# A change to a kernel

A Trainium2 kernel in raw Bass. Each change is traced through the code before it is run; then its result is given, and at the end why.

## The inputs

From the reference program:

~~~python
kernel_name = 'mk_prb_d1_jaxref_r8_855086'
_drawn_inputs = setup_inputs
def setup_inputs(seed: int=0):
    np.random.seed(seed)
    _w = jnp.asarray
    def _L0_attn_setup():
        import jax, jax.numpy as jnp
        import numpy as np
        DIM = 128
        NUM_HEADS = 16
        key = jax.random.key(seed)
        k_x, k_qw, k_qb, k_pw, k_pb = jax.random.split(key, 5)
        x = jax.random.normal(k_x, (2, 256, DIM), dtype=jnp.float32)
        s = 1.0 / np.sqrt(DIM)
        qkv_w = jax.random.uniform(k_qw, (3 * DIM, DIM), minval=-s, maxval=s, dtype=jnp.float32)
        qkv_b = jax.random.uniform(k_qb, (3 * DIM,), minval=-s, maxval=s, dtype=jnp.float32)
        proj_w = jax.random.uniform(k_pw, (DIM, DIM), minval=-s, maxval=s, dtype=jnp.float32)
        proj_b = jax.random.uniform(k_pb, (DIM,), minval=-s, maxval=s, dtype=jnp.float32)
        return {'x': x, 'qkv_w': qkv_w, 'qkv_b': qkv_b, 'proj_w': proj_w, 'proj_b': proj_b}
    _L0_attn_in = _L0_attn_setup()
    def _L0_ffn_setup():
        import jax, jax.numpy as jnp
        import numpy as np
        B, T, D, H, E, TOPK = (2, 256, 128, 512, 8, 2)
        def sq_relu(x):
            return jnp.square(jax.nn.relu(x))
        key = jax.random.key(seed)
        ks = jax.random.split(key, 6)
        s = 0.02
        return {'x': jax.random.normal(ks[0], (B, T, D), dtype=jnp.float32), 'W_router': jax.random.normal(ks[1], (D, E), dtype=jnp.float32) * s, 'W_up': jax.random.normal(ks[2], (E, D, H), dtype=jnp.float32) * s, 'W_down': jax.random.normal(ks[3], (E, H, D), dtype=jnp.float32) * s, 'W_sh_up': jax.random.normal(ks[4], (D, H), dtype=jnp.float32) * s, 'W_sh_down': jax.random.normal(ks[5], (H, D), dtype=jnp.float32) * s}
    _L0_ffn_in = _L0_ffn_setup()
    _d = {'L0_attn_x': _L0_attn_in['x'], 'L0_attn_qkv_w': _L0_attn_in['qkv_w'], 'L0_attn_qkv_b': _L0_attn_in['qkv_b'], 'L0_attn_proj_w': _L0_attn_in['proj_w'], 'L0_attn_proj_b': _L0_attn_in['proj_b'], 'L0_ffn_W_router': _L0_ffn_in['W_router'], 'L0_ffn_W_up': _L0_ffn_in['W_up'], 'L0_ffn_W_down': _L0_ffn_in['W_down'], 'L0_ffn_W_sh_up': _L0_ffn_in['W_sh_up'], 'L0_ffn_W_sh_down': _L0_ffn_in['W_sh_down']}
    _x0 = _d['L0_attn_x']
    _d['L0_attn_x'] = jax.random.normal(jax.random.fold_in(jax.random.key(seed), 1), (16, 256, 128), dtype=_x0.dtype)
    del _x0
    return _d
def setup_inputs(seed=0):
    import zlib
    import numpy as np
    out = dict(_drawn_inputs(seed))
    spreads = {}
    factors = {'L0_ffn_W_router': 3.229, 'L0_ffn_W_up': 3.105, 'L0_ffn_W_down': 2.84}
    for name, (base, spread) in spreads.items():
        noise = np.random.default_rng([zlib.crc32(name.encode()), seed]).standard_normal(out[name].shape)
        drawn = base * np.exp(spread * noise) if base else spread * noise
        out[name] = jnp.asarray(drawn.astype(out[name].dtype))
    for name, factor in factors.items():
        out[name] = (out[name] * factor).astype(out[name].dtype)
    return out
~~~

## The kernel

This version passes the check below. Parts that the changes do not touch are left out, as marked.

~~~python
from contextlib import ExitStack
import concourse.bass as bass
from concourse import mybir
F32 = mybir.dt.float32
F32R = mybir.dt.float32r
I32 = mybir.dt.int32
ALU = mybir.AluOpType
ACT = mybir.ActivationFunctionType
AX_X = mybir.AxisListType.X
P = 128
B, T, D = 16, 256, 128
NH, HD = 16, 8
QUADS, LANES = 4, 4
TT = T // P
TILES = B * TT
E, H = 8, 512
# ... lines 17 to 21 left out
VW = 32
ONE = 2 * HD
CHUNK = 4
CHUNKS = TILES // CHUNK
# ... lines 26 to 29 left out
PAIRS = TILES + E - 1
NT = 2 * PAIRS
LATE = FFNS - 4
ROUTED_AT = 9
TURN = {(-2, 3): 1, (-2, 5): 2, (-1, 0): 3, (-1, 2): 4, (-1, 4): 5, (-1, 6): 6, (-1, 7): 7}
# ... lines 35 to 40 stand in the diff
EARLY = 1
ADDED = [(b, j) for b in range(ROUTED_AT + 1, ROUTED_AT + 5) for j in (1, 4, 7)] + [(B - 2, 2), (B - 1, 1)]
ADD = {s: c for c, s in enumerate(ADDED)}
# ... lines 44 to 46 left out
WIDE = 256
FILL = {(-2, 3): 22, (-1, 0): 16}
def build(nc, x, wqkvT, bqkv, wprojT, bproj, w_router, w_up, w_down, w_sup, w_sdown, slots, results, out):
    with ExitStack() as ctx:
        tagged = nc.dram_tensor("tagged", (NT * P, ROW), F32, kind="Internal").ap()
        answers = nc.dram_tensor("answers", (W * P + NT * P, D), F32, kind="Internal").ap()
        def sb(name, shape, dt=F32):
            return ctx.enter_context(nc.sbuf_tensor(name, shape, dt))
        def bank(name, n=1):
            return ctx.enter_context(nc.psum_tensor(name, [P, 512 * n], F32))
        def sem(name):
            return ctx.enter_context(nc.semaphore(name))
        X = sb("X", [P, TILES, ROW])
        xT_hi = sb("xT_hi", [P, B * T], F32R)
        xT_lo = sb("xT_lo", [P, B * T], F32R)
        up_hi = sb("up_hi", [P, H], F32R)
        up_lo = sb("up_lo", [P, H], F32R)
        block_w = sb("block_w", [P, 4, H])
        block_hi = sb("block_hi", [P, 2, H], F32R)
        block_lo = sb("block_lo", [P, 2, H], F32R)
        block_relu = sb("block_relu", [P, 2, 2 * T])
        down_w = sb("down_w", [P, FFNS, HC, D])
        w_hi = sb("w_hi", [P, E + 3 * D], F32R)
        w_lo = sb("w_lo", [P, E + 3 * D], F32R)
        wv_hi, wv_lo = (w[:, E:E + D] for w in (w_hi, w_lo))
        wqk_hi, wqk_lo = (w[:, E + D:].rearrange("p (n d) -> p n d", n=2) for w in (w_hi, w_lo))
        wproj = sb("wproj", [P, D])
        wrouter = sb("wrouter", [P, E])
        ident = sb("ident", [P, P])
        bias = sb("bias", [P, 2])
        bias_rows = sb("bias_rows", [P, 2 * D])
# ... lines 78 to 92 left out
        pair_hi = sb("pair_hi", [P, 2, P], F32R)
        pair_lo = sb("pair_lo", [P, 2, P], F32R)
# ... lines 95 to 102 stand in the diff
        k_bands = sb("k_bands", [P, BANDS, QUADS, T], F32R)
        v_ones = sb("v_ones", [P, 2, TT, NH * VW])
        probs = sb("probs", [P, 4, 1024])
        maxes = sb("maxes", [P, 2, TT, LANES, 2])
        max_rows = sb("max_rows", [8, 2, T], F32R)
        out_raw = sb("out_raw", [P, 2, T])
        recips = sb("recips", [P, 2, 2 * TT * LANES])
# ... lines 110 to 118 stand in the diff
        xs = [a.rearrange("p (k d) -> p k d", d=ROW) for a in
# ... lines 120 to 127 stand in the diff
            return down_w[:, LATE:].rearrange("p e c d -> p (e c d)")[:, k * w:k * w + w].rearrange("p (t e) -> p t e", e=E)
        sbank = bank("sbank", 2)
        tbank = bank("tbank", 2)
        obank = bank("obank")
        pbank = bank("pbank")
        wbank = bank("wbank")
        fbank = bank("fbank")
# ... lines 135 to 147 left out
        v_ones_set = sem("v_ones_set")
# ... lines 149 to 153 left out
        bias_ready = sem("bias_ready")
# ... lines 155 to 160 left out
        pooled_ready = sem("pooled_ready")
        chunk_turned = sem("chunk_turned")
# ... lines 163 to 168 stand in the diff
        expert_starts_ready = sem("expert_starts_ready")
        selectors_ready = sem("selectors_ready")
        same_ready = sem("same_ready")
        later_ready = sem("later_ready")
        tile_sums_done = sem("tile_sums_done")
        tile_sums_kept = sem("tile_sums_kept")
        counts_kept = sem("counts_kept")
        chosen_ready = sem("chosen_ready")
# ... lines 177 to 191 left out
        result_ready = sem("result_ready")
# ... lines 193 to 198 left out
        resid_biased = sem("resid_biased")
        qk_projected = sem("qk_projected")
# ... lines 201 to 207 stand in the diff
        relu_ready = sem("relu_ready")
        hidden0_ready = sem("hidden0_ready")
        hidden1_ready = sem("hidden1_ready")
        batch_projected = sem("batch_projected")
# ... lines 212 to 219 left out
        values_done = sem("values_done")
# ... lines 221 to 229 left out
        def wait(eng, s, n):
            if n > 0:
                eng.wait_ge(s, n)
# ... lines 233 to 254 left out
        def _(sp):
# ... lines 256 to 265 left out
            sp.dma_start(rawsh, w_sup).then_inc(shared_up_loaded, 16)
            tokens(3, 20, 26)
            tokens(4, 26, 32)
            sp.dma_start(down_w[:, 0], w_sdown.rearrange("(c p) d -> p c d", p=P)).then_inc(shared_down_loaded, 16)
            rows_of = wprojT.rearrange("(n g q d) c -> n q g d c", n=2, g=2, q=LANES)
            for n in range(2):
                for q in range(LANES):
                    for g in range(2):
                        to = 64 * n + 16 * q + HD * g
                        sp.dma_start(wproj[to:to + HD], rows_of[n, q, g]).then_inc(weights_loaded[4], 16)
            sp.wait_ge(bands_set, 2)
            def residual(b):
                sp.dma_start(resid[:, b % 2, :].rearrange("p (t d) -> p t d", t=TT),
                             xv[:, b * TT:b * TT + TT, :]).then_inc(resid_loaded[b % 2], 16)
            def place(c, dst, src, part):
# ... lines 281 to 287 stand in the diff
                place(c, q_bands, part_hi[:, r, 0, :], 0)
# ... lines 289 to 295 stand in the diff
                sp.wait_ge(max_rows_ready, 2 * c + n + 1)
                sp.dma_start(q_bands[TOP::32, c % BANDS, 2 * n:2 * n + 2, :].bitcast(F32),
                             max_rows[:, n, :].bitcast(F32)).then_inc(maxes_placed[n], 16)
            def store(c):
                if c < LAST:
                    sp.wait_ge(batch_final, c + 1)
                else:
                    sp.wait_ge(late_final, c - LAST + 1)
                sp.dma_start(ov[:, c * TT:c * TT + TT, :], X[:, c * TT:c * TT + TT, 0:D]).then_inc(stored, 16)
            def gather(c):
                wait(sp, batch_final, c - RING + 1)
                rows_ = answers[0:W * P, :].rearrange("(p w) d -> p w d", w=W)
                sp.dma_start(gathered[:, c % RING], rows_[:, c * 2 * TT:(c + 1) * 2 * TT, :]).then_inc(rows_gathered[c % RING], 16)
# ... lines 309 to 336 left out
            def routed():
# ... lines 338 to 353 left out
                sp.wait_ge(batch_added, ROUTED_AT)
# ... lines 355 to 363 left out
            for b in ITERATIONS:
                body(b)
                if b in (1, 2, 4, 5):
                    if b == 4:
                        sp.wait_ge(places_ready, 2)
# ... lines 369 to 374 stand in the diff
                    routed()
            for c in range(LAST + 1, B):
                store(c)
            sp.wait_ge(stored, 16 * B)
        @block.gpsimd
        def _(pool):
            nc.gpsimd.memset(ident[:], 0.0).then_inc(ident_ready, 1)
# ... lines 382 to 385 left out
            nc.gpsimd.memset(v_ones[:], 0.0).then_inc(v_ones_set, 1)
# ... lines 387 to 395 stand in the diff
                nc.gpsimd.iota(tags[:], pattern=[[1, 2], [2, TILES]], base=-W * P, channel_multiplier=W,
# ... lines 397 to 399 left out
                nc.gpsimd.iota(block_index[:], pattern=[[1, PAIRS]], base=0, channel_multiplier=0,
                               allow_small_or_imprecise_dtypes=True).then_inc(selectors_ready, 1)
            def add_bias(b):
                pool.wait_ge(resid_loaded[b % 2], 16 * (b // 2 + 1))
                x2 = resid[:, b % 2, :].rearrange("p (t d) -> p t d", t=TT)
                nc.gpsimd.tensor_tensor(x2, x2, bias_rows[:, D:].unsqueeze(1).to_broadcast([P, TT, D]),
                                        ALU.add).then_inc(resid_biased, 1)
# ... lines 407 to 446 left out
            def split(src):
                nc.gpsimd.tensor_copy(up_hi[:], src).then_inc(up_hi_ready, 1)
                pool.wait_ge(up_hi_ready, 1)
                nc.gpsimd.tensor_tensor(up_lo[:], src, up_hi[:].bitcast(F32), ALU.subtract).then_inc(up_lo_ready, 1)
# ... lines 451 to 460 left out
            for h in range(2):
# ... lines 462 to 469 stand in the diff
                ins.then_inc(pool_link, 1)
                pool.wait_ge(pool_link, links[0])
            def place():
# ... lines 473 to 476 left out
                for k in range(2):
# ... lines 478 to 482 left out
                    nc.gpsimd.tensor_tensor(tags[:, k, :], tags[:, k, :], chosen_rows[:, 2, :], ALU.subtract).then_inc(tags_set, 1)
                    pool.wait_ge(places_ready, k + 1)
# ... lines 485 to 491 stand in the diff
                    add_bias(b)
                if b == FIRST[0]:
# ... lines 494 to 505 stand in the diff
                    for p in range(-1, PAIRS + 1):
                        routed_step(p)
        @block.scalar
        def _(act):
            def high_part(c):
                act.wait_ge(chunk_turned, c + 1)
                nc.scalar.activation(xT_hi[:, 512 * c:512 * c + 512], t_half[c % 2], ACT.Copy).then_inc(xT_hi_ready, 1)
# ... lines 513 to 515 left out
            def standardise(c):
                for t in range(CHUNK * c, CHUNK * c + CHUNK):
                    ins = nc.scalar.activation(X[:, t, 0:D], X[:, t, 0:D], ACT.Identity, bias=norms[:, 2, t:t + 1],
                                               scale=norms[:, 1, t:t + 1])
# ... lines 520 to 536 left out
            nc.scalar.activation(bias_rows[:], wbank[:, 128:384], ACT.Copy).then_inc(bias_ready, 1)
            act.wait_ge(bias_ready, 1)
            def after(b):
                if b == -2:
# ... lines 541 to 544 left out
                    act.dma_start(dst[:, 0:4 * some].rearrange("p (n w) -> p n w", w=some),
                                  src.unsqueeze(1).to_broadcast([P, 4, some])).then_inc(slots_zeroed, 16)
# ... lines 547 to 570 stand in the diff
                nc.scalar.activation(out_raw[:, n], obank[:, n * T:n * T + T], ACT.Copy).then_inc(out_kept, 1)
            def keep_maxima(c, n):
                act.wait_ge(maxes_turned, 2 * c + n + 1)
                wait(act, maxes_placed[n], 16 * c)
                a = T * (1 - n)
                nc.scalar.activation(max_rows[:, n, :], wbank[0:8, a:a + T], ACT.Copy).then_inc(max_rows_ready, 1)
            def keep_attn_T(c, with_maxima):
# ... lines 578 to 580 left out
                wait(act, batch_projected, c)
# ... lines 582 to 600 stand in the diff
                    if A:
                        act.wait_ge(scores_T_done, b * SLOTS + j + 1)
                        wait(act, values_done, b * QUADS + j // 2 - 1)
                        nc.scalar.activation(probs[:, j % 4, :], tbank[:], ACT.Exp, scale=SCALE).then_inc(exps_ready, 1)
                    if j == 0 and A:
# ... lines 606 to 618 stand in the diff
                        keep_output(b, 0)
                    if j == 4 and F:
                        keep_attn_T(b - 1, N)
                    if j == 4 and N:
# ... lines 623 to 628 stand in the diff
                    act.wait_ge(s, n)
            def step(p, i, c):
                if has(p + 1):
                    act.wait_ge(block_w_loaded[(c + 1) % 4], i * 16 + ((c + 1) // 4 + 1) * 16)
                    wait_any(block_up_done, p * 2)
                    nc.scalar.activation(block_hi[:, (c + 1) % 2, :], block_w[:, (c + 1) % 4, :], ACT.Copy).then_inc(block_hi_ready, 1)
                if has(p):
                    for k in range(2):
                        act.wait_ge(block_up_done, p * 2 + (k + 1))
                        wait_any(block_squared, p * 2 + (k - 1))
                        nc.scalar.activation(block_relu[:, k, :], (t_half, (wbank[:], fbank[:]))[c % 2][k], ACT.Relu).then_inc(block_relu_ready, 1)
                if has(p + 1):
                    act.wait_ge(pair_turned, p + 2)
                    nc.scalar.activation(pair_hi[:].rearrange("p k d -> p (k d)"), s_half[0][:, 0:2 * P],
                                         ACT.Copy).then_inc(pair_hi_ready, 1)
                if has(p - 1):
# ... lines 645 to 647 left out
                    nc.scalar.activation(ys[:, 2 * r:2 * r + 2, :].rearrange("p k d -> p (k d)"), pbank[:, 0:2 * D],
                                         ACT.Copy).then_inc(result_ready, 1)
            for b in ITERATIONS:
# ... lines 651 to 656 stand in the diff
            chain = [0]
# ... lines 658 to 661 left out
            def statistics(t0, t1):
# ... lines 663 to 670 left out
                nc.vector.tensor_scalar(norms[:, 0, t0:t1], mean_var[:, t0:t1, 1], EPS, None, ALU.add).then_inc(variances_ready, 1)
# ... lines 672 to 687 left out
            def low_part(c):
                dve.wait_ge(xT_hi_ready, c + 1)
                cols = slice(512 * c, 512 * c + 512)
# ... lines 691 to 736 left out
            def choose(j):
# ... lines 738 to 743 left out
                def first(k):
                    link(nc.vector.tensor_reduce(chosen_rows[:, 2, :], work, AX_X, ALU.max))
                    link(nc.vector.tensor_tensor(table(1 + k), work, bc(chosen_rows[:, 2, :]), ALU.is_equal))
# ... lines 747 to 753 stand in the diff
                    best(0, p)
                if j == 3:
                    first(0)
                if j == 4:
                    link(nc.vector.scalar_tensor_tensor(out=rest, in0=table(1), scalar=-2.0, in1=p, op0=ALU.mult, op1=ALU.add))
                if j == 5:
# ... lines 760 to 766 stand in the diff
                if j == 8:
                    link(nc.vector.tensor_scalar(chosen_rows[:, 2, :], chosen_rows[:, 2, :], 1e-6, None, ALU.add))
# ... lines 769 to 773 left out
            def place(j):
# ... lines 775 to 782 left out
                if j == 1:
# ... lines 784 to 787 left out
                    nc.vector.tensor_scalar(tile_counts[:, 4, 1:E], ends[:, 0:E - 1], float(2 * P), None, ALU.mult).then_inc(expert_starts_ready, 1)
# ... lines 789 to 791 left out
                if j >= 2:
                    for e in ((0, 1, 2), (3, 4), (5, 6))[j - 2]:
                        link(nc.vector.scalar_tensor_tensor(out=block_expert[:], in0=block_index[:], scalar=ends[0:1, e:e + 1],
                                                            in1=block_expert[:], op0=ALU.is_ge, op1=ALU.add))
# ... lines 796 to 809 stand in the diff
                wait(dve, maxes_turned, 2 * (c - 1) + g // 2 + 1)
                nc.vector.tensor_reduce(maxes[:, g // 2, :, 2 * pair:2 * pair + 2, g % 2].rearrange("p t q -> p q t"),
                                        sbank[:].rearrange("p (q t k) -> p q t k", q=2, t=TT), AX_X, ALU.max,
                                        negate=True).then_inc(maxes_ready, 1)
# ... lines 814 to 832 stand in the diff
                m = wbank[:, 0:TT * P].rearrange("p (t q c) -> p t q c", t=TT, q=LANES)
                nc.vector.reciprocal(recips[:, n, :].rearrange("p (t q g) -> p t q g", t=TT, q=LANES), m[:, :, :, ONE::HD]).then_inc(recips_ready, 1)
# ... lines 835 to 842 left out
            def add_batch(c):
                dve.wait_ge(batch_projected, c + 1)
# ... lines 845 to 869 left out
            def body(b):
                F, A, N, Q = has_end(b), has_values(b), has_maxima(b), has_projections(b)
                for j in range(SLOTS):
# ... lines 873 to 882 left out
                    if (b, j) in FINAL:
# ... lines 884 to 899 stand in the diff
                        add_batch(b - 1)
# ... lines 901 to 903 left out
            def step(p, i, c):
                if has(p + 1):
                    dve.wait_ge(block_hi_ready, p + 2)
                    nc.vector.tensor_tensor(block_lo[:, (c + 1) % 2, :], block_w[:, (c + 1) % 4, :],
                                            block_hi[:, (c + 1) % 2, :].bitcast(F32), ALU.subtract).then_inc(block_lo_ready, 1)
# ... lines 909 to 930 left out
        def _(pe):
            def three(o, lh, ll, rh, rl):
                nc.tensor.matmul(o, lh, rl, start=True, stop=False)
                nc.tensor.matmul(o, ll, rh, start=False, stop=False)
                return nc.tensor.matmul(o, lh, rh, start=False, stop=True)
            def transposed(c):
# ... lines 937 to 940 left out
                else:
                    pe.wait_ge(pooled_ready, c + 1 - (CHUNKS - POOLED))
                wait(pe, xT_lo_ready, c - 1)
                for t in range(CHUNK):
                    ins = nc.tensor.transpose(t_half[c % 2][:, t * P:t * P + P], X[:, CHUNK * c + t, 0:D], ident[:])
                ins.then_inc(chunk_turned, 1)
# ... lines 947 to 959 stand in the diff
            for qk in range(2):
                a = 1024 + D * qk
# ... lines 962 to 964 left out
            fill(6)
# ... lines 966 to 1009 stand in the diff
                    if c == 0:
                        pe.wait_ge(counts_kept, 1)
                else:
                    pe.wait_ge(relu_ready, 2 * c + 1)
# ... lines 1014 to 1017 left out
            def down_and_project(c, t):
                pe.wait_ge(hidden0_ready, c + 1)
                pe.wait_ge(hidden1_ready, c + 1)
# ... lines 1021 to 1058 left out
                ins.then_inc(attn_turned, 1)
            def values(c, g):
# ... lines 1061 to 1066 stand in the diff
                for kt in range(TT):
                    for q in range(LANES):
# ... lines 1069 to 1072 left out
                ins.then_inc(values_done, 1)
            def scores(b, j):
                N, A = has_maxima(b), has_values(b)
# ... lines 1076 to 1103 left out
            def body(b):
                F, A, N, Q = has_end(b), has_values(b), has_maxima(b), has_projections(b)
                for j in range(SLOTS):
                    if b == -1 and j == 0:
                        pe.wait_ge(v_ones_set, 2)
                        pe.wait_ge(weights_loaded[4], 16 * NH)
# ... lines 1110 to 1113 left out
                    if j == 0:
                        if A:
                            wait(pe, attn_ready, 2 * b - 1)
# ... lines 1117 to 1119 left out
                        if F:
                            values(b - 1, 3)
# ... lines 1122 to 1129 stand in the diff
                            up(b - 1, 0)
                        if b == B - 1:
# ... lines 1132 to 1143 left out
                    if j == 3:
                        if F and A:
# ... lines 1146 to 1153 stand in the diff
                        if N:
                            if b == 0:
# ... lines 1156 to 1163 left out
                    if j == 6 and A:
# ... lines 1165 to 1167 left out
                            pe.wait_ge(max_rows_ready, 2 * b + 3)
                        turn(b, 0)
# ... lines 1170 to 1176 stand in the diff
                        route(ROUTE[b, j])
            def wait_any(s, n):
# ... lines 1179 to 1182 left out
            def step(p, i, c):
# ... lines 1184 to 1199 left out
                if has(p - 1):
                    wait_any(result_ready, p - 1)
# ... lines 1202 to 1208 left out
                if has(p + 1):
                    pe.reg_load(experts[(c - 1) % 2], block_down[0:1, bass.ds(p + 1, 1)])
# ... lines 1211 to 1218 stand in the diff
                pe.wait_ge(block_expert_ready, 2)
                pe.wait_ge(down_loaded, 16 * E)
                steps(step, pe)
            for b in ITERATIONS:
                body(b)
                if b == -1:
                    pe.wait_ge(xT_lo_ready, CHUNKS)
# ... lines 1226 to 1246 left out
~~~

## The check

Each version is built for the chip and then run in the instruction-level simulator with its race detector on. The run must end, and the outputs must be finite and agree with the reference within bounds. A version can fail by a data race, a semaphore race, a deadlock, NaN or inf, wrong values, a read of memory that it has not written, or a refusal by the build. The simulator fills memory that was never written with NaN and refuses most reads of bytes that still belong to an earlier tile.

## Change 1, to the kernel above

~~~diff
--- before.py
+++ after.py
@@ -35,6 +35,8 @@
 ROUTE = {(-2, 2): 0, (-1, 1): 1, (-1, 3): 2, (-1, 4): 3, (-1, 5): 4, (-1, 7): 5, (0, 0): 6, (0, 1): 7}
 CHOOSE = {(0, 3): (0, 1), (0, 4): (2,), (0, 5): (3,), (0, 6): (4,), (0, 7): (5,), (1, 0): (6,), (3, 0): (7,), (3, 3): (8,), (3, 5): (9,), (3, 6): (10,)}
 PLACE = {(1, 2): 0, (1, 3): 1, (2, 2): 2, (3, 2): 3, (4, 2): 4}
+PROJECT = {(c - 2, 1) if c < 3 else (0, 3): (c, (0, 1)) for c in range(4)}
+PROJECT.update({(c - 3, 1 + 2 * qk): (c, (qk,)) for c in range(4, B) for qk in range(2)})
 FIRST = (1, 6)
 W = 2 * TILES
 ROW = D + 1
@@ -95,8 +97,12 @@
         gathered = sb("gathered", [P, RING, 2 * TT, D])
         resid = sb("resid", [P, 2, TT * D])
         early = sb("early", [P, EARLY, TT * D])
-        later = sb("later", [P, 2, TILES * E])
+        later = sb("later", [P, 2, TILES * E], F32R)
         same = sb("same", [P, E])
+        same_once = sb("same_once", [P, E], F32R)
+        sel = sb("sel", [P, 2, P], F32R)
+        chosen = sb("chosen", [P, TILES, E], F32R)
+        tile_sums = sb("tile_sums", [P, 2, P], F32R)
         part_hi = sb("part_hi", [P, 2, 2, T], F32R)
         part_lo = sb("part_lo", [P, 2, 2, T], F32R)
         q_bands = sb("q_bands", [P, BANDS, QUADS, T], F32R)
@@ -110,9 +116,10 @@
         attn = sb("attn", [P, TT, D])
         attn_T = sb("attn_T", [P, T])
         relu_T = sb("relu_T", [P, 2 * T])
+        relu_T1 = sb("relu_T1", [P, 2 * T])
         hidden_T = sb("hidden_T", [P, HC, T])
+        v_late = sb("v_late", [P, B - 10, TT * (E + D)])
         rows = probs[0:1].rearrange("p a b -> p (a b)")
-        sel = gathered[:, 0, 0:2, :]
         rawsh = out_raw[:].rearrange("p n t -> p (n t)")
         wst = gathered[:, 1].rearrange("p a d -> p (a d)")[:, 0:3 * D]
         homes = gathered[:, 1:3].rearrange("p r a d -> p (r a d)")
@@ -120,8 +127,16 @@
               (homes[:, 0:2 * ROW], homes[:, 2 * ROW:4 * ROW], homes[:, 4 * ROW:6 * ROW], relu_T[:, 0:2 * ROW])]
         hr = probs[:, 0:2].rearrange("p r (c m) -> p r c m", c=HC)
         ys = gathered[:, 0]
+        def v_home(c):
+            w = TT * (E + D)
+            if c < 7:
+                a = block_w[:].rearrange("p r h -> p (r h)")[:, c * w:c * w + w]
+            elif c < 10:
+                a = block_relu[:].rearrange("p r h -> p (r h)")[:, (c - 7) * w:(c - 6) * w]
+            else:
+                a = v_late[:, c - 10, :]
+            return a.rearrange("p (t w) -> p t w", t=TT)
         last_hidden = block_w[:].rearrange("p r (c m) -> p (r c) m", m=T)[:, 0:HC]
-        tile_sums = gathered[:, 0, 2:4, :]
         counts = down_w[:, LATE:].rearrange("p e c d -> p (e c d)")[:, 6 * TILES * E:7 * TILES * E + E]
         def table(k):
             w = TILES * E
@@ -163,6 +178,7 @@
         xT_hi_ready = sem("xT_hi_ready")
         xT_lo_ready = sem("xT_lo_ready")
         logits_ready = sem("logits_ready")
+        v_kept = sem("v_kept")
         exp_logits_ready = sem("exp_logits_ready")
         dve_link = sem("dve_link")
         pool_link = sem("pool_link")
@@ -201,7 +217,6 @@
         qk_hi_ready = sem("qk_hi_ready")
         qk_lo_ready = sem("qk_lo_ready")
         bands_placed = [sem("bands_placed0"), sem("bands_placed1")]
-        v_projected = sem("v_projected")
         v_ready = sem("v_ready")
         attn_turned = sem("attn_turned")
         attn_T_ready = sem("attn_T_ready")
@@ -281,7 +296,7 @@
                 sp.dma_start(dst[part::4, c % BANDS, :, :].bitcast(F32), src.bitcast(F32)).then_inc(bands_placed[c % 2], 16)
             def bands(c):
                 r = c % 2
-                sp.wait_ge(qk_hi_ready, c + 1)
+                sp.wait_ge(qk_hi_ready, 2 * c + 2)
                 if c == 1:
                     sp.wait_ge(slots_zeroed, 32)
                 wait(sp, scores_T_done, (c - BANDS + 1) * SLOTS)
@@ -289,7 +304,7 @@
                 place(c, q_bands, part_hi[:, r, 0, :], 2)
                 place(c, k_bands, part_hi[:, r, 1, :], 0)
                 place(c, k_bands, part_hi[:, r, 1, :], 1)
-                sp.wait_ge(qk_lo_ready, c + 1)
+                sp.wait_ge(qk_lo_ready, 2 * c + 2)
                 place(c, q_bands, part_lo[:, r, 0, :], 1)
                 place(c, k_bands, part_lo[:, r, 1, :], 2)
             def maxima(c, n):
@@ -369,6 +384,7 @@
                     for e in {1: range(2), 2: range(2, 4), 4: range(4, 6), 5: range(6, 8)}[b]:
                         sp.dma_start(down_w[:, e + 1], w_down[e].rearrange("(c p) d -> p c d", p=P)).then_inc(down_loaded, 16)
                 if b == 6:
+                    sp.wait_ge(v_ready, 7)
                     for q in range(4):
                         load_w(q, q)
                 if b == ROUTED_AT:
@@ -387,9 +403,9 @@
             pool.wait_ge(v_ones_set, 1)
             nc.gpsimd.memset(v_ones[:].rearrange("p r t (h c) -> p (r t h) c", c=VW)[:, :, ONE:ONE + 1], 1.0).then_inc(v_ones_set, 1)
             def selectors():
-                nc.gpsimd.memset(sel, 1.0).then_inc(selectors_ready, 1)
+                nc.gpsimd.memset(sel[:].bitcast(F32), 1.0).then_inc(selectors_ready, 1)
                 pool.wait_ge(selectors_ready, 1)
-                nc.gpsimd.affine_select(out=sel[:, 0, :], in_=sel[:, 0, :], compare_op=ALU.is_gt, fill=0.0, base=0,
+                nc.gpsimd.affine_select(out=sel[:, 0, :], in_=sel[:, 0, :].bitcast(F32), compare_op=ALU.is_gt, fill=0.0, base=0,
                                         pattern=[[1, P]], channel_multiplier=-1).then_inc(selectors_ready, 1)
                 nc.gpsimd.iota(tile_starts[:], pattern=[[2 * P, TILES]], base=0, channel_multiplier=0,
                                allow_small_or_imprecise_dtypes=True).then_inc(selectors_ready, 1)
@@ -462,8 +478,9 @@
                 nc.gpsimd.tensor_copy(later[:, h, 0:TILES * E].rearrange("p (t e) -> p t e", e=E),
                                       same[:].unsqueeze(1).to_broadcast([P, TILES, E])).then_inc(later_ready, 1)
                 pool.wait_ge(later_ready, 2 * h + 1)
-                nc.gpsimd.affine_select(out=later[:, h, 0:TILES * E], in_=later[:, h, 0:TILES * E], compare_op=ALU.is_gt, fill=0.0,
+                nc.gpsimd.affine_select(out=later[:, h, 0:TILES * E], in_=later[:, h, 0:TILES * E].bitcast(F32), compare_op=ALU.is_gt, fill=0.0,
                                         base=-P * h, pattern=[[1, TILES * E]], channel_multiplier=-1).then_inc(later_ready, 1)
+            nc.gpsimd.tensor_copy(same_once[:], same[:]).then_inc(later_ready, 1)
             links = [0]
             def link(ins):
                 links[0] += 1
@@ -485,7 +502,22 @@
                     pool.wait_ge(tags_set, k + 3)
                 nc.gpsimd.tensor_copy(X[:, :, D:ROW], tags[:, 0, :].unsqueeze(2)).then_inc(tags_set, 1)
                 pool.wait_ge(tags_set, 5)
+            def hidden0(c):
+                pool.wait_ge(relu_ready, 2 * c + 1)
+                wait(pool, batch_projected, c)
+                nc.gpsimd.tensor_tensor(hidden_T[:, 0:2, :].rearrange("p c m -> p (c m)"), relu_T[:], relu_T[:],
+                                        ALU.mult).then_inc(hidden0_ready, 1)
+            def keep_values(c):
+                pool.wait_ge(v_kept, c + 1)
+                wait(pool, values_done, (c - 1) * QUADS)
+                nc.gpsimd.tensor_tensor(
+                    v_ones[:, c % 2, :, :].rearrange("p t (h c) -> p t h c", c=VW)[:, :, :, 0:HD],
+                    v_home(c)[:, :, E:].rearrange("p t (h d) -> p t h d", d=HD),
+                    bias_rows[:, 0:D].rearrange("p (h d) -> p h d", d=HD).unsqueeze(1).to_broadcast([P, TT, NH, HD]),
+                    ALU.add).then_inc(v_ready, 1)
             pool.wait_ge(bias_ready, 1)
+            pool.wait_ge(v_ones_set, 2)
+            keep_values(0)
             sent = 0
             for b in range(B):
                 if b < 2:
@@ -494,12 +526,16 @@
                     place()
                     pool.wait_ge(slots_zeroed, 32)
                 for j in range(SLOTS):
-                    if b > 1 and j == 3:
-                        add_bias(b)
                     if (b, j) >= FIRST and sent < 2 * TILES:
                         after_scores(b, j)
                         dispatch(sent)
                         sent += 1
+                    if b > 0 and j == 3:
+                        hidden0(b - 1)
+                    if b > 1 and j == 5:
+                        add_bias(b)
+                    if b + 1 < B and j == 6:
+                        keep_values(b + 1)
                     if (b, j) in ADD:
                         add_rows(ADD[b, j])
                 if b == ROUTED_AT:
@@ -547,24 +583,29 @@
                     act.dma_start(dst[:, 4 * some:], src[:, 0:all_ - 4 * some]).then_inc(slots_zeroed, 16)
             def routing(b, j):
                 if (b, j) == (0, 2):
-                    act.wait_ge(logits_ready, CHUNKS)
-                    nc.scalar.activation(table(0).rearrange("p t e -> p (t e)"), fbank[:, 0:TILES * E], ACT.Exp,
-                                         scale=-1.0).then_inc(exp_logits_ready, 1)
-                    act.wait_ge(exp_logits_ready, 1)
+                    act.wait_ge(v_kept, B)
+                    for c0, c1, a in ((0, 7, block_w), (7, 10, block_relu), (10, B, v_late)):
+                        n = (c1 - c0) * TT
+                        a = a[:].rearrange("p r h -> p (r h)")[:, 0:n * (E + D)].rearrange("p (t w) -> p t w", t=n)
+                        nc.scalar.activation(table(0)[:, c0 * TT:c1 * TT, :], a[:, :, 0:E], ACT.Exp, scale=-1.0).then_inc(exp_logits_ready, 1)
+                    act.wait_ge(exp_logits_ready, 3)
                     nc.scalar.activation(table(0), table(0), ACT.Identity, bias=1.0).then_inc(exp_logits_ready, 1)
                 if (b, j) == (1, 0):
                     act.wait_ge(tile_sums_done, 1)
-                    nc.scalar.activation(tile_sums.rearrange("p h d -> p (h d)"), fbank[:, 0:2 * P], ACT.Copy).then_inc(tile_sums_kept, 1)
+                    nc.scalar.activation(tile_sums[:].rearrange("p h d -> p (h d)"), fbank[:, 0:2 * P], ACT.Copy).then_inc(tile_sums_kept, 1)
                 if (b, j) == (1, 1):
                     act.wait_ge(counted, 1)
                     nc.scalar.activation(counts, fbank[:, 0:TILES * E + E], ACT.Copy).then_inc(counts_kept, 1)
-            def high_qk(c):
-                act.wait_ge(qk_projected, c + 1)
+            def keep_route(c):
+                for h, b in enumerate((fbank, obank)):
+                    act.wait_ge(logits_ready, 2 * c + h + 1)
+                    nc.scalar.activation(v_home(2 * c + h), b[:].rearrange("p (t w) -> p t w", t=TT)[:, :, 0:E + D],
+                                         ACT.Copy).then_inc(v_kept, 1)
+            def high_qk(c, qk):
+                act.wait_ge(qk_projected, 2 * c + 2)
                 wait(act, bands_placed[c % 2], 96 * (c // 2))
-                for qk in range(2):
-                    ins = nc.scalar.activation(part_hi[:, c % 2, qk, :], pbank[:, qk * T:qk * T + T], ACT.Identity,
-                                               bias=bias[:, qk:qk + 1])
-                ins.then_inc(qk_hi_ready, 1)
+                nc.scalar.activation(part_hi[:, c % 2, qk, :], pbank[:, qk * T:qk * T + T], ACT.Identity,
+                                     bias=bias[:, qk:qk + 1]).then_inc(qk_hi_ready, 1)
             def keep_output(c, n):
                 act.wait_ge(values_done, c * QUADS + 2 * n + 2)
                 wait(act, out_turned, 2 * (c - 1) + n + 1)
@@ -582,19 +623,12 @@
                 nc.scalar.activation(attn_T[:], wbank[:, 0:T], ACT.Copy).then_inc(attn_T_ready, 1)
             def relu(c, n):
                 act.wait_ge(up_done, 2 * c + n + 1)
-                if n == 0:
-                    wait(act, hidden1_ready, c)
-                else:
-                    act.wait_ge(hidden0_ready, c + 1)
-                nc.scalar.activation(relu_T[:], fbank[:], ACT.Relu).then_inc(relu_ready, 1)
+                wait(act, (hidden0_ready, hidden1_ready)[n], c)
+                nc.scalar.activation((relu_T, relu_T1)[n][:], fbank[:], ACT.Relu).then_inc(relu_ready, 1)
             def last_relu(n):
                 act.wait_ge(last_up_done, n + 1)
                 nc.scalar.activation(last_hidden[:, 2 * n:2 * n + 2, :].rearrange("p c m -> p (c m)"), s_half[n],
                                      ACT.Relu).then_inc(last_relu_ready, 1)
-            def square(c):
-                act.wait_ge(relu_ready, 2 * c + 1)
-                wait(act, batch_projected, c)
-                nc.scalar.activation(hidden_T[:, 0:2, :].rearrange("p c m -> p (c m)"), relu_T[:], ACT.Square).then_inc(hidden0_ready, 1)
             def body(b):
                 F, A, N, Q = has_end(b), has_values(b), has_maxima(b), has_projections(b)
                 for j in range(SLOTS):
@@ -606,13 +640,15 @@
                         keep_maxima(b, 1)
                     if j == 1 and F:
                         keep_output(b - 1, 1)
-                    if j == 1 and Q:
-                        high_qk(b + 2)
+                    if j == 1 and b < 1:
+                        for qk in range(2):
+                            high_qk(b + 2, qk)
+                    if j in (5, 6) and (b, 3) in PROJECT:
+                        high_qk(b + 3, j - 5)
                     if j in (1, 3) and b == B - 1:
                         last_relu(j // 2)
                     if j == 2 and F and A:
                         relu(b - 1, 0)
-                        square(b - 1)
                     if j == 3 and F and A:
                         relu(b - 1, 1)
                     if j == 5 and A:
@@ -623,6 +659,8 @@
                         keep_maxima(b + 1, 0)
                     if (b, j) in TURN:
                         prepare(TURN[b, j])
+                    if (b, j) in ROUTE:
+                        keep_route(ROUTE[b, j])
                     routing(b, j)
             def wait_any(s, n):
                 if not isinstance(n, int) or n > 0:
@@ -651,6 +689,7 @@
                 body(b)
                 after(b)
                 if b == ROUTED_AT:
+                    act.wait_ge(v_ready, 10)
                     steps(step, act)
         @block.vector
         def _(dve):
@@ -747,7 +786,7 @@
                 if j == 0:
                     for e in range(E):
                         nc.vector.memset(rank[:, e:e + 1], float(E - e))
-                    dve.wait_ge(exp_logits_ready, 2)
+                    dve.wait_ge(exp_logits_ready, 4)
                 if j == 1:
                     link(nc.vector.reciprocal(p, p))
                 if j == 2:
@@ -760,7 +799,7 @@
                     best(1, rest)
                 if j == 6:
                     first(1)
-                    nc.vector.tensor_tensor(table(5), table(1), table(2), ALU.add).then_inc(chosen_ready, 1)
+                    nc.vector.tensor_tensor(chosen[:], table(1), table(2), ALU.add).then_inc(chosen_ready, 1)
                 if j == 7:
                     dve.wait_ge(places_ready, 2)
                     link(nc.vector.tensor_tensor(chosen_rows[:, 2, :], chosen_rows[:, 0, :], chosen_rows[:, 1, :], ALU.add))
@@ -796,14 +835,12 @@
                 if j == 4:
                     nc.vector.tensor_scalar(block_down[:], block_expert[:], 1.0, float(H), ALU.add, ALU.mult).then_inc(block_expert_ready, 1)
                     nc.vector.tensor_scalar(block_up[:], block_expert[:], float(P), None, ALU.mult).then_inc(block_expert_ready, 1)
-            def low_qk(c):
-                dve.wait_ge(qk_hi_ready, c + 1)
+            def low_qk(c, qk):
+                dve.wait_ge(qk_hi_ready, 2 * c + 2)
                 dve.wait_ge(bias_ready, 1)
-                for qk in range(2):
-                    ins = nc.vector.scalar_tensor_tensor(
-                        out=part_lo[:, c % 2, qk, :], in0=pbank[:, qk * T:qk * T + T], scalar=bias[:, qk:qk + 1],
-                        in1=part_hi[:, c % 2, qk, :].bitcast(F32), op0=ALU.add, op1=ALU.subtract)
-                ins.then_inc(qk_lo_ready, 1)
+                nc.vector.scalar_tensor_tensor(
+                    out=part_lo[:, c % 2, qk, :], in0=pbank[:, qk * T:qk * T + T], scalar=bias[:, qk:qk + 1],
+                    in1=part_hi[:, c % 2, qk, :].bitcast(F32), op0=ALU.add, op1=ALU.subtract).then_inc(qk_lo_ready, 1)
             def row_maxima(c, j):
                 g, pair = j // 2, j % 2
                 dve.wait_ge(scores_done, c * SLOTS + j + 1)
@@ -814,19 +851,12 @@
             def hidden1(c):
                 dve.wait_ge(relu_ready, 2 * c + 2)
                 wait(dve, batch_projected, c)
-                nc.vector.tensor_tensor(hidden_T[:, 2:4, :].rearrange("p c m -> p (c m)"), relu_T[:], relu_T[:],
+                nc.vector.tensor_tensor(hidden_T[:, 2:4, :].rearrange("p c m -> p (c m)"), relu_T1[:], relu_T1[:],
                                         ALU.mult).then_inc(hidden1_ready, 1)
             def last_squares(n):
                 o = last_hidden[:, 2 * n:2 * n + 2, :].rearrange("p c m -> p (c m)")
                 dve.wait_ge(last_relu_ready, n + 1)
                 nc.vector.tensor_tensor(o, o, o, ALU.mult).then_inc(last_squared, 1)
-            def keep_values(c):
-                dve.wait_ge(v_projected, c + 1)
-                nc.vector.tensor_tensor(
-                    v_ones[:, c % 2, :, :].rearrange("p t (h c) -> p t h c", c=VW)[:, :, :, 0:HD],
-                    pbank[:, 0:2 * D].rearrange("p (t h d) -> p t h d", t=TT, d=HD),
-                    bias_rows[:, 0:D].rearrange("p (h d) -> p h d", d=HD).unsqueeze(1).to_broadcast([P, TT, NH, HD]),
-                    ALU.add).then_inc(v_ready, 1)
             def normalise(c, n):
                 dve.wait_ge(out_turned, 2 * c + n + 1)
                 wait(dve, attn_turned, c)
@@ -884,16 +914,21 @@
                         first_expert(FINAL[b, j])
                     if divmod(b * SLOTS + j - 1, SLOTS) in FINAL:
                         second_expert(FINAL[divmod(b * SLOTS + j - 1, SLOTS)])
-                    if j == 2 and Q:
-                        low_qk(b + 2)
+                    if j == 2 and b < 1:
+                        for qk in range(2):
+                            low_qk(b + 2, qk)
+                    if j == 0 and b > 0 and Q and b != ROUTED_AT + 1:
+                        for qk in range(2):
+                            low_qk(b + 2, qk)
+                    if j == 7 and b == ROUTED_AT:
+                        for qk in range(2):
+                            low_qk(b + 3, qk)
                     if j == 3 and F:
                         normalise(b - 1, 1)
                     if j in (2, 4) and b == B - 1:
                         last_squares(j // 2 - 1)
                     if j == 4 and F and A:
                         hidden1(b - 1)
-                    if j == 5 and N:
-                        keep_values(b + 1)
                     if j == 6 and A:
                         normalise(b, 0)
                     if j == 7 and F:
@@ -947,13 +982,16 @@
             def route(c):
                 pe.wait_ge(wrouter_split, 1)
                 pe.wait_ge(xT_lo_ready, c + 1)
-                for t in range(CHUNK * c, CHUNK * c + CHUNK):
-                    cols = slice(t * P, t * P + P)
-                    ins = three(fbank[:, t * E:t * E + WIDE], xT_hi[:, cols], xT_lo[:, cols], w_hi[:, 0:WIDE], w_lo[:, 0:WIDE])
-                ins.then_inc(logits_ready, 1)
-            def fill(n):
+                for h, b in enumerate((fbank, obank)):
+                    wait(pe, v_kept, 2 * c + h - 1)
+                    for t in range(TT):
+                        a = (2 * c + h) * T + t * P
+                        cols = slice(a, a + P)
+                        ins = three(b[:, t * WIDE:t * WIDE + WIDE], xT_hi[:, cols], xT_lo[:, cols], w_hi[:, 0:WIDE], w_lo[:, 0:WIDE])
+                    ins.then_inc(logits_ready, 1)
+            def fill(n, to=obank):
                 for _ in range(n):
-                    nc.tensor.matmul(obank[:, 0:P], ident[:], ident[:], start=True, stop=True)
+                    nc.tensor.matmul(to[:, 0:P], ident[:], ident[:], start=True, stop=True)
             pe.wait_ge(ident_ready, 2)
             fill(11)
             pe.wait_ge(bias_spread, 1)
@@ -966,44 +1004,33 @@
             transposed(0)
             fill(7)
             pe.wait_ge(wqk_split, 1)
-            chosen = table(5).rearrange("p t e -> p (t e)")
+            all_chosen = chosen[:].rearrange("p t e -> p (t e)")
             def sum_tiles():
                 pe.wait_ge(chosen_ready, 1)
                 pe.wait_ge(selectors_ready, 4)
                 for h in range(2):
-                    ins = nc.tensor.matmul(fbank[:, h * P:h * P + P], chosen[:, h * P:h * P + P], sel[:, 1, :], start=True, stop=True)
+                    ins = nc.tensor.matmul(fbank[:, h * P:h * P + P], all_chosen[:, h * P:h * P + P], sel[:, 1, :], start=True, stop=True)
                 ins.then_inc(tile_sums_done, 1)
             def count():
                 pe.wait_ge(tile_sums_kept, 1)
-                pe.wait_ge(later_ready, 4)
+                pe.wait_ge(later_ready, 5)
                 n = TILES * E
-                nc.tensor.matmul(fbank[:, 0:n], sel[:, 0, :], chosen, start=True, stop=False)
+                nc.tensor.matmul(fbank[:, 0:n], sel[:, 0, :], all_chosen, start=True, stop=False)
                 for h in range(2):
                     nc.tensor.matmul(fbank[:, 0:n], tile_sums[:, h, :], later[:, h, 0:n], start=False, stop=h == 1)
                 for h in range(2):
-                    ins = nc.tensor.matmul(fbank[:, n:n + E], tile_sums[:, h, :], same[:], start=h == 0, stop=h == 1)
+                    ins = nc.tensor.matmul(fbank[:, n:n + E], tile_sums[:, h, :], same_once[:], start=h == 0, stop=h == 1)
                 ins.then_inc(counted, 1)
             def tokens_T(c):
                 cols = slice(c * T, c * T + T)
                 return xT_hi[:, cols], xT_lo[:, cols]
-            def project(c):
+            def project(c, parts):
                 pe.wait_ge(xT_lo_ready, c // 2 + 1)
-                wait(pe, v_ready, c - 1)
-                if c == ROUTED_AT + 3:
-                    pe.wait_ge(result_ready, PAIRS)
-                for qk in range(2):
-                    ins = three(pbank[:, qk * T:qk * T + T], wqk_hi[:, qk, :], wqk_lo[:, qk, :], *tokens_T(c))
-                ins.then_inc(qk_projected, 1)
-            def project_values(c):
-                if c + 1 < B:
-                    pe.wait_ge(qk_lo_ready, c + 2)
-                else:
-                    pe.wait_ge(v_ready, c)
-                h, l = tokens_T(c)
-                for t in range(TT):
-                    s = slice(t * P, t * P + P)
-                    ins = three(pbank[:, t * D:t * D + D], h[:, s], l[:, s], wv_hi, wv_lo)
-                ins.then_inc(v_projected, 1)
+                for qk in parts:
+                    wait(pe, qk_lo_ready, 2 * c)
+                    if c == ROUTED_AT + 4:
+                        pe.wait_ge(result_ready, PAIRS)
+                    three(pbank[:, qk * T:qk * T + T], wqk_hi[:, qk, :], wqk_lo[:, qk, :], *tokens_T(c)).then_inc(qk_projected, 1)
             def up(c, n):
                 if n == 0:
                     wait(pe, batch_added, c)
@@ -1061,6 +1088,8 @@
                 pe.wait_ge(exps_ready, c * SLOTS + 2 * g + 2)
                 if g == 0:
                     pe.wait_ge(v_ready, c + 1)
+                    if c == 0:
+                        pe.wait_ge(v_kept, B)
                     wait(pe, out_kept, 2 * c)
                 if g == 2:
                     pe.wait_ge(out_kept, 2 * c + 1)
@@ -1122,8 +1151,8 @@
                         if b == 1:
                             sum_tiles()
                     if j == 1:
-                        if Q:
-                            project(b + 2)
+                        if (b, j) in PROJECT:
+                            project(*PROJECT[b, j])
                         if b == 1:
                             count()
                         if F and A:
@@ -1146,8 +1175,8 @@
                             up(b - 1, 1)
                         if b == B - 1:
                             last_up(1)
-                        if N:
-                            project_values(b + 1)
+                        if (b, j) in PROJECT:
+                            project(*PROJECT[b, j])
                     if j == 4:
                         if F:
                             turn_attn(b - 1)
@@ -1170,7 +1199,9 @@
                         values(b, 2)
                     if j == 7 and F and A:
                         down_and_project(b - 1, 1)
-                    fill(FILL.get((b, j), 0))
+                    if (b, j) in FILL:
+                        pe.wait_ge(bias_ready, 1)
+                        fill(FILL[b, j], wbank)
                     if (b, j) in TURN:
                         transposed(TURN[b, j])
                     if (b, j) in ROUTE:
@@ -1211,8 +1242,7 @@
             def routed():
                 pe.wait_ge(maxes_ready, (ROUTED_AT + 2) * SLOTS)
                 pe.wait_ge(exps_ready, (ROUTED_AT + 1) * SLOTS)
-                pe.wait_ge(qk_lo_ready, ROUTED_AT + 3)
-                pe.wait_ge(v_ready, ROUTED_AT + 2)
+                pe.wait_ge(qk_lo_ready, 2 * (ROUTED_AT + 4))
                 pe.wait_ge(attn_ready, 2 * ROUTED_AT + 1)
                 pe.wait_ge(max_rows_ready, 2 * ROUTED_AT + 3)
                 pe.wait_ge(batch_added, ROUTED_AT)
~~~

### Trace

1. The diff, in order.
- `PROJECT` schedules q/k projections: c=0,1,2 at (-2,1), (-1,1), (0,1); c=3 at (0,3); c≥4 split over (c-3,1) and (c-3,3).
- New SBUF tensors: `same_once`, `sel`, `chosen`, `tile_sums`, `relu_T1`, `v_late`; `later` becomes F32R.
- `v_home(c)` puts batch c in `block_w`, `block_relu` or `v_late`.
- `v_kept` is added and `v_projected` goes. `qk_projected`, `qk_hi_ready` and `qk_lo_ready` now count 2 per batch.
- SP: `bands` waits are doubled; `load_w` at b=6 waits `v_ready` 7.
- Pool: F32R selectors, `same_once`, `hidden0`, `keep_values`; `add_bias` moves to j=5.
- ACT: three Exp pieces, `keep_route`, `high_qk` per part, `relu` into two buffers, `square` removed.
- DVE: `choose` waits 4, `chosen` is the output, `low_qk` is per part, `keep_values` is removed.
- PE: `route` alternates `fbank`/`obank`, later fills go to `wbank`, `project` is per part, `project_values` is removed.

2. Do the homes fit? One batch takes TT*(E+D) = 2*136 = 272 words. `block_w` has 2048 words and holds 7*272 = 1904. `block_relu` has 1024 and holds 816. `v_late` is [P,6,272] for c=10..15. The Exp views take n=14, 6 and 12 tiles, or 1904, 816 and 1632 words, and fill `table(0)` tiles 0:14, 14:20 and 20:32. The views and homes agree. New space is about 11.6 KB per partition; the full total cannot be formed from the printed lines.

3. Is a routing bank overwritten while ACT reads it? Batch i=2c+h uses `fbank` for h=0 and `obank` for h=1. Its predecessor in that bank is i-2, kept when `v_kept` is i-1, and PE has `wait(pe, v_kept, 2 * c + h - 1)`. For c=0 there is no wait and no earlier reader shown. For c=3 the waits are 5 and 6; for c=7 they are 13 and 14. ACT waits `logits_ready` 2c+h+1, incremented after both tiles of the bank. Two tiles at pitch 256 make exactly 512 columns. The second tile's start clears bits but not data, and the first tile's group is already closed.

4. Does attention enter `obank` too soon? `values(0,0)` adds `pe.wait_ge(v_kept, B)`, and ACT performs `keep_route(7)` at (0,1) with no need of `values`. The later `sum_tiles` in `fbank` comes on PE after that wait, so both banks are released. The moved fills write `wbank[:, 0:P]`, the bank ACT read for `bias_rows`; `pe.wait_ge(bias_ready, 1)` orders that read. Other setup readers of `wbank`, if any, are in lines left out.

5. Are `pbank` parts safe as one bank? For c=4, PE waits `qk_lo_ready` 8 before each part, meaning batches 0..3 are read. ACT waits `qk_projected` 10 before either part, so it does not read while part 1 is written. DVE waits `qk_hi_ready` 10, so it does not overlap ACT. PE's project(5) waits 10 low parts. That makes PE, ACT and DVE strictly alternate.

6. Does every projection have its readers? c=0,1,2: ACT (b,1), DVE (b,2), b=-2..0. c=3: PE (0,3), ACT (0,5),(0,6), DVE (1,0). c=4: PE (1,1),(1,3), ACT (1,5),(1,6), DVE (2,0). c=11 is low at (9,0). c=12 is projected at (9,1),(9,3), and DVE lowers it at (9,7); (10,0) is excluded. `routed` waits 2*13=26, reached by c=0..12. c=13 is projected at (10,1) behind `result_ready` PAIRS, which guards `pbank` from `ys`. c=15 is projected at (12,1),(12,3) and lowered at (13,0). No count is skipped or doubled.

7. `part_hi` and `part_lo` reuse: `high_qk(c)` waits `bands_placed[c % 2]` 96*(c//2), six DMAs of 16 per earlier batch of that parity. `low_qk` follows through `qk_hi_ready`, so the DMA reads of both parts of c-2 have landed.

8. Does `keep_values` on Pool touch PSUM? Its inputs are `v_home` and `bias_rows`, both SBUF, and the output is `v_ones`; the Trainium skill's GPSIMD page forbids only PSUM. It waits `v_kept` c+1 and `values_done` (c-1)*4. For c=2 that is 4, the last read of slot 0 by batch 0. For c=15 it is 56, or batches through 13. Pool also waits `v_ones_set` 2 and `bias_ready` 1 before the first call.

9. Can Pool stall the pipeline in a cycle? `keep_values(0)` needs ACT's (-2,2), which needs no later Pool loop work on the printed lines. At b=1 `place()` runs before `hidden0(0)`; `expert_starts_ready` comes from DVE at (1,3) and counts from ACT at (1,1), neither needing hidden 0. `hidden0(b-1)` at j=3 needs `relu(b-1,0)` from ACT slot 2. `keep_values(b+1)` at j=6 needs `values(b-1,3)`, issued by PE at (b,0). Parts of `after_scores`, `dispatch` and `add_rows` are left out, so their waits cannot be traced; no cycle appears in the printed ones.

10. Are homes overwritten while live? SP waits `v_ready` 7 before `load_w`, covering c=0..6 in `block_w`. ACT's logit Exp at (0,2) precedes its later exps, which feed the `values_done` that `keep_values(6)` awaits. ACT waits `v_ready` 10 before steps write `block_relu`, covering c=7..9. c≥10 has its own tensor.

11. Two relu buffers: `relu(c,0)` waits `hidden0_ready` c and `relu(c,1)` waits `hidden1_ready` c, so each buffer has been squared. `up(c,1)` waits `relu_ready` 2c+1 before reusing `fbank`. Both squares wait `batch_projected` c for `hidden_T`. Pool produces c=0..14 for b=1..15, exactly the relus issued.

12. Routing count operands: `all_chosen`, `sel`, `tile_sums`, `later` and `same_once` are all F32R, so no matmul mixes types. Values are 0, 1 or tile counts up to 128, small integers. `sel[:,1,:]` is written through a bitcast F32 memset of 1.0; would the builder want a rounded writer? The kernel already writes `q_bands` and `k_bands` through bitcast F32 DMAs, though a memset is not identical. The Trainium skill does not say, and no printed line refuses it. `later_ready` reaches 2+2+1=5 and PE waits 5; `selectors_ready` still reaches 4; `exp_logits_ready` reaches 3+1=4 and DVE waits 4.

13. Weighing. No printed line gives a fault. The remaining doubts are the builder's view of the F32R memset and of the 8-column matmul, the unseen space total, and unseen Pool waits. The riskiest new access is routing data in `obank` ahead of attention values; `pe.wait_ge(v_kept, B)` closes it. The other is reuse of `block_w`, closed by `sp.wait_ge(v_ready, 7)`. The forecast is a pass.

Verdict before the run: it passes the check (chance of passing: 77 in 100).

### Result

The version passed the check. It also gave the right result on a Trainium2 chip.

## Why change 1 passed

A near version deadlocked:

~~~text
DeadlockException: Deadlock detected!
simulate(): machine quiescent with 5 timeline(s) still parked — deadlock:
  The program has branches, so an instruction said to be still to come may never run.
  Core 0: PE is stuck at I-4588 (EventSemaphore, just before kernel.py:1096): v_ready (Sem190) is 1 and must be >= 2. Everything found on this core that adds to it has run; PL I-680 (TensorTensor, kernel.py:513) is the last in program order.
[cut]
~~~

From that version to this one:

~~~diff
--- before.py
+++ after.py
@@ -527,10 +527,14 @@
                     pool.wait_ge(slots_zeroed, 32)
                 for j in range(SLOTS):
-                    if b > 1 and j == 3:
-                        add_bias(b)
                     if (b, j) >= FIRST and sent < 2 * TILES:
                         after_scores(b, j)
                         dispatch(sent)
                         sent += 1
+                    if b > 0 and j == 3:
+                        hidden0(b - 1)
+                    if b > 1 and j == 5:
+                        add_bias(b)
+                    if b + 1 < B and j == 6:
+                        keep_values(b + 1)
                     if (b, j) in ADD:
                         add_rows(ADD[b, j])
~~~

The easiest place to break was the move of `keep_values` from DVE to Pool. Batch 0 is kept before Pool's loop, and every later batch depends on one call inside it: `if b + 1 < B and j == 6: keep_values(b + 1)`. PE's `values(c, 0)` waits `v_ready` c + 1, so batch 1 needs the second increment.

The near version lacks that call. Its message says PE is stuck with `v_ready` at 1 where 2 is needed, and that everything found that adds to it has run, PL I-680, a TensorTensor, being the last. That fits the single `keep_values(0)`. The near version also lacks `hidden0(b - 1)`, the only printed producer of `hidden0_ready` once `square` is gone. PE's `down_and_project` and ACT's `relu(c, 0)` for c ≥ 1 wait on it, so that loss would likely block too; the printed message does not name it.

In the passing version Pool makes 1 + 15 = 16 `v_ready` increments and 15 of `hidden0_ready`. Reuse is held by `wait(pool, values_done, (c - 1) * QUADS)` for the two `v_ones` slots and by SP's `v_ready` 7 and ACT's `v_ready` 10 for the homes. The rule comes from the code and the message: each wait value needs enough increments that can run.

The trace in hindsight. The forecast was right. Steps 8, 9 and 11 decided it: `v_ones` slot reuse, the order of Pool's new calls, and `hidden0_ready` for batches 0 to 14. Step 8 recounts: `values_done` 4 for batch 2, 56 for batch 15. Step 6's counts also hold: 26 low parts before `routed`.

Step 11's "`up(c,1)` waits `relu_ready` 2c+1 before reusing `fbank`" agrees with the printed line of `up`.

Step 9 rested on left-out lines of `after_scores`, `dispatch` and `add_rows`; step 3 on unseen earlier bank readers; step 4 on unseen setup readers of `wbank`. The result settles, for build and simulator, the F32R memset, the 8-column matmul, the space total and the unseen Pool waits; the chip gave the right result.

To carry over. When a semaphore's producer moves to another engine's loop, count its increments over all trips, the call before the loop included, against the largest wait, and check that nothing ahead of each call on that engine needs it.
